# A change to a kernel

A Trainium2 kernel in raw Bass. Each change is traced through the code before it is run; then its result is given, and at the end why.

## The inputs

From the reference program:

~~~python
kernel_name = 'mk_macaron_d2_jaxref_r8_5c6e75'
~~~

The reference program's inputs, by name, type and shape:

~~~text
L0_attn_x: float32 [8, 512, 128]
L0_attn_A: float32 [32, 32]
L0_attn_Bm: float32 [32, 32]
L0_attn_C: float32 [128, 32]
L0_attn_D: float32 [128]
L0_attn_W_in: float32 [32, 128]
L0_attn_b_in: float32 [32]
L0_ffn_gate_w: float32 [8, 128]
L0_ffn_w1: float32 [8, 128, 512]
L0_ffn_b1: float32 [8, 512]
L0_ffn_w2: float32 [8, 512, 128]
L0_ffn_b2: float32 [8, 128]
L1_attn_w_qkv: float32 [128, 384]
L1_attn_w_out: float32 [128, 128]
L1_ffn_ln_gamma: float32 [128]
L1_ffn_ln_beta: float32 [128]
L1_ffn_mu: float32 [128, 16, 16]
L1_ffn_scale: float32 [1]
L1_ffn_w1: float32 [16, 128, 32]
L1_ffn_b1: float32 [16, 32]
L1_ffn_w2: float32 [16, 32, 128]
L1_ffn_b2: float32 [16, 128]
~~~

## The kernel

This version passes the check below. Parts that the changes do not touch are left out, as marked.

~~~python
from contextlib import ExitStack
import itertools
import concourse.bass as bass
import numpy as np
from concourse import mybir
F32 = mybir.dt.float32
BF16 = mybir.dt.bfloat16
I32 = mybir.dt.int32
ALU = mybir.AluOpType
ACT = mybir.ActivationFunctionType
AX = mybir.AxisListType
P = 128
B, S, D = 8, 512, 128
T = B * S // P
TB = S // P
N = 32
# ... lines 17 to 24 left out
H, DH = 16, 8
Q_PART, K_PART = (0, 0, 1, 0, 2, 1), (0, 1, 0, 2, 0, 1)
STACK = DH * len(Q_PART)
E_AT = (0, 512, 1024, 896)
E_LEN = 1280
BIG = 1e30
MINUS_ONES = float(np.array([0xBF80BF80], np.uint32).view(np.float32)[0])
STACKS = 4
# ... lines 33 to 38 left out
def shape_constants():
# ... lines 40 to 44 left out
    c[:, C_TCOL:C_TCOL + T] = np.arange(T)
# ... lines 46 to 49 left out
    return c
def rotary_constants():
# ... lines 52 to 60 stand in the diff
    return c
def later(i):
    return not isinstance(i, int) or i > 0
def peeled(engine, start, stop, body):
    body(start)
    with engine.Fori(start + 1, stop) as i:
        body(i)
class Chain:
    def __init__(self, engine, sem, n=0):
        self.engine, self.sem, self.n = engine, sem, n
        self.shift = 0
    def mark(self, instruction):
        instruction.then_inc(self.sem, 1)
        self.n += 1
    def sync(self):
        self.engine.wait_ge(self.sem, self.n + self.shift)
    def __call__(self, instruction):
        self.mark(instruction)
        self.sync()
def build(nc, a, consts, rotary, out, xhat_dram, yrow_dram, stages="fsf"):
    ctx = ExitStack()
    with ctx:
        def sb(name, shape, dt=F32):
            return ctx.enter_context(nc.sbuf_tensor(name, shape, dt))
        def sem(name):
            return ctx.enter_context(nc.semaphore(name))
# ... lines 87 to 101 left out
        arena2 = sb("arena2", [P, 10752])
        arena3 = sb("arena3", [P, 2 * TB * E_LEN])
        arena4 = sb("arena4", [P, 8192])
        def carve(area, at, shape, dt=F32):
            n = int(np.prod(shape)) * (2 if dt == BF16 else 4) // 4
            v = area[:, at:at + n]
            if dt != F32:
                v = v.bitcast(dt)
            names = "abcde"[:len(shape)]
            return v.rearrange(f"p ({' '.join(names)}) -> p {' '.join(names)}", **dict(zip(names[1:], shape[1:]))) if len(shape) > 1 else v
# ... lines 112 to 190 left out
        wqkv = sb("wqkv", [P, 3 * D])
        wqk = sb("wqk", [P, 2, P])
        wqk_turned = sb("wqk_turned", [P, 2, P])
        wout = sb("wout", [P, D])
        q_stack = [carve(arena, 2048 * i, (H // 2, S), BF16) for i in range(STACKS)]
        k_stack = [carve(arena2, 2048 * i, (H // 2, S), BF16) for i in range(STACKS)]
        prob_e = [carve(arena3, TB * E_LEN * i, (TB, E_LEN)) for i in range(2)]
        v_aug = [carve(arena4, 2048 * i, (TB, H, 32)) for i in range(2)]
        v_halves = [carve(arena4, 2048 * i, (4 * TB, 2, 2, 32)) for i in range(2)]
        o_t = [carve(arena4, 4096 + 1024 * i, (2, S)) for i in range(2)]
# ... lines 201 to 206 stand in the diff
        m_cut = sb("m_cut", [P, 2, TB, 2, 3, H // 4], BF16)
        m_rows = carve(arena2, 10240, (2, S), BF16)[0:3 * H // 2]
        o_den = sb("o_den", [P, 2 * H])
        o_tok = carve(arena2, 9216, (TB, D))
        o_hd = arena2[:, 9728:9728 + S]
        attw_in, att_w = sem("attw_in"), sem("att_w")
        mixw_in, mix_set = sem("mixw_in"), [sem(f"mix_set{i}") for i in range(4)]
        x_in = [sem(f"x_in{i}") for i in range(4)]
        cst_in, w1_in, w2_in, bias_in, biasrow_in = (sem(n) for n in (
            "cst_in", "w1_in", "w2_in", "bias_in", "biasrow_in"))
        gate_in, scanw_in, a_in = sem("gate_in"), sem("scanw_in"), sem("a_in")
        bf_ready, zeroed, bias_cut, turned_w, placed_w = (sem(n) for n in (
            "bf_ready", "zeroed", "bias_cut", "turned_w", "placed_w"))
        pow_mm, pow_kept, scan_kept = sem("pow_mm"), sem("pow_kept"), sem("scan_kept")
        stored_out, rows_zeroed = sem("stored_out"), sem("rows_zeroed")
        x_done = [sem(f"x_done{i}") for i in range(len(stages) + 1)]
        def mix_loads(sp):
            if "a" in stages:
                sp.dma_start(rot[:], rotary).then_inc(attw_in, 16)
                sp.dma_start(wqkv[:], a["L1_attn_w_qkv"]).then_inc(attw_in, 16)
                for gp, j in itertools.product(range(2), range(4)):
                    rows = a["L1_attn_w_out"].rearrange("(a g e l c) d -> a g l e c d", a=2, g=2, e=2, l=2)[j % 2, gp, j // 2]
                    sp.dma_start(wout[64 * gp + 16 * j:64 * gp + 16 * j + 16], rows).then_inc(attw_in, 16)
# ... lines 230 to 281 left out
        def setup_vector(dve, chain):
# ... lines 283 to 288 left out
            if "f" in stages:
                dve.wait_ge(bias_in, 16)
                v, left = bsplit[:, 0, :], bsplit[:, 1, :]
                part = [bparts[:, r, :] for r in range(3)]
# ... lines 293 to 297 left out
        def scan_setup_scalar(act):
# ... lines 299 to 301 left out
            for j in range(NJ):
                rows = cols = slice(N * j, N * j + N)
# ... lines 304 to 352 left out
        GT = 8
        GROUPS = T // GT
        stat_sem, var_sem, root_sem, ready_sem = sem("stat"), sem("var"), sem("root"), sem("ready")
# ... lines 356 to 361 stand in the diff
                return
            taken.add(("take", n, g))
            stats_chain.engine = dve
            if n == 0:
                dve.wait_ge(x_in[g], 16)
            else:
                dve.wait_ge(x_done[n], GT * g + GT)
            for t in range(GT * g, GT * g + GT):
                nc.vector.bn_stats(half_stats[:, t, :], x[:, t, :]).then_inc(stat_sem, 1)
            dve.wait_ge(stat_sem, T * n + GT * g + GT)
            c = slice(GT * g, GT * g + GT)
            me, m2e, mo, m2o = (half_stats[:, c, k] for k in (1, 2, 4, 5))
            nc.vector.tensor_tensor(st[:, 2, c], me, mo, ALU.add)
            nc.vector.tensor_tensor(st[:, 3, c], me, mo, ALU.subtract)
            stats_chain(nc.vector.tensor_tensor(st[:, 4, c], m2e, m2o, ALU.add))
            nc.vector.tensor_scalar(mean[:, c], st[:, 2, c], 0.5, None, ALU.mult)
            stats_chain(nc.vector.scalar_tensor_tensor(st[:, 5, c], st[:, 3, c], float(P // 4), st[:, 3, c], ALU.mult, ALU.mult))
            stats_chain(nc.vector.tensor_tensor(st[:, 6, c], st[:, 4, c], st[:, 5, c], ALU.add))
            scale, shift = ((1.0 + EPS) / P, EPS * EPS) if stages[n] == "m" else (1.0 / P, EPS)
            nc.vector.tensor_scalar(st[:, 7, c], st[:, 6, c], scale, shift, ALU.mult, ALU.add).then_inc(var_sem, 1)
        def stats_root(act, n, g):
            if n == len(stages) or ("root", n, g) in taken:
                return
            taken.add(("root", n, g))
            c = slice(GT * g, GT * g + GT)
            act.wait_ge(var_sem, GROUPS * n + g + 1)
            nc.scalar.activation(st[:, 8, c], st[:, 7, c], ACT.Sqrt).then_inc(root_sem, 1)
        def stats_finish(dve, n, g):
            if n == len(stages) or ("finish", n, g) in taken:
                return
            taken.add(("finish", n, g))
            c = slice(GT * g, GT * g + GT)
            dve.wait_ge(root_sem, GROUPS * n + g + 1)
            stats_chain(nc.vector.reciprocal(rstd[:, c], st[:, 8, c]))
            nc.vector.scalar_tensor_tensor(shift_by[:, c], mean[:, c], -1.0, rstd[:, c], ALU.mult, ALU.mult).then_inc(ready_sem, 1)
            if n in after_finish:
                after_finish[n](dve, g)
# ... lines 399 to 406 left out
        def wait_normed(engine, s, at, t):
            g, r = t // GT, t % GT
            if g < SHARED:
                engine.wait_ge(s["normed"], at["normed"] + t + 1)
            elif r < TB:
                engine.wait_ge(s["normed"], at["normed"] + GT * SHARED + TB * (g - SHARED) + r + 1)
            else:
                engine.wait_ge(s["normed_v"], at["normed_v"] + TB * (g - SHARED) + r - TB + 1)
        def normalise_vector(dve, n, s, at, g, stored=None, stored_at=None):
            if g < SHARED:
                return
            dve.wait_ge(ready_sem, GROUPS * n + g + 1)
            dve.wait_ge(s["turned"], at["turned"] + GT * g)
# ... lines 420 to 425 left out
        def normalise_scalar(act, n, s, at, stored=None, stored_at=None):
            def tiles(g):
                act.wait_ge(ready_sem, GROUPS * n + g + 1)
                for r in range(GT if g < SHARED else TB):
                    if r % TB == 0 and g:
                        act.wait_ge(s["turned"], at["turned"] + GT * g - TB + r)
# ... lines 432 to 436 left out
                for h in range(2):
                    act.wait_ge(s["turned"], at["turned"] + GT * g + TB * h + TB)
# ... lines 439 to 449 left out
        ffn_sems = {k: sem(f"f_{k}") for k in FFN_COUNTS}
        ffn_rings = {k: [sem(f"f_{k}{i}") for i in range(len(v))] for k, v in RING_COUNTS.items()}
        chains = {"f": 0, "m": 0}
        def ffn(n):
# ... lines 454 to 458 left out
            def sync(sp):
                rows = xhat_dram.rearrange("(t p) d -> p t d", p=P)
                for i in range(GROUPS):
                    for h in range(2):
                        wait_normed(sp, s, at, GT * i + TB * h + TB - 1)
                        sp.dma_start(rows[:, GT * i + TB * h:GT * i + TB * h + TB, :], xh[:, 4 * h:4 * h + 4, :]).then_inc(stored[h], 16)
# ... lines 465 to 471 left out
            def vector(dve):
# ... lines 473 to 480 left out
                top, esum, prob, first, dest, lane, row = (r_t[:, k, :] for k in range(7))
# ... lines 482 to 703 left out
        def scan(n):
# ... lines 705 to 708 left out
            def vector(dve):
                for g in range(2):
                    dve.wait_ge(s["ub_mm"], g + 1)
                    nc.vector.tensor_copy(half(state, g), bank[4 + g][:]).then_inc(s["level_done"], 1)
                for l in range(LEVELS):
                    for g in range(2):
                        dve.wait_ge(s["level_mm"], 2 * l + g + 1)
                        dve.wait_ge(s["level_done"], 2 * l + g + 1)
                        nc.vector.tensor_tensor(half(state, g), half(state, g), bank[6 + g][:], ALU.add).then_inc(s["level_done"], 1)
                for b in range(B):
                    dve.wait_ge(s["y_mm"], b + 1)
                    dve.wait_ge(s["d_added"], b + 1)
                    tiles = x[:, TB * b:TB * b + TB, :].rearrange("p t d -> p (t d)")
                    nc.vector.tensor_tensor(tiles, tiles, bank[4 + b % 4][:], ALU.add).then_inc(x_done[n + 1], TB)
                    if b % 2:
                        stats_after(dve, n + 1, b // 2)
            def half(v, g):
                return v[:, 4 * g:4 * g + 4, :].rearrange("p b c -> p (b c)")
            def gpsimd(pool):
                pool.wait_ge(scanw_in, 16 * (2 + 3 * NJ))
                for b in range(B):
                    wait_normed(pool, s, at, TB * b + TB - 1)
                    tiles = x[:, TB * b:TB * b + TB, :]
                    pool.tensor_tensor(tiles, tiles, d_rep[:].unsqueeze(1).to_broadcast([P, TB, D]), ALU.add).then_inc(s["d_added"], 1)
            def scalar(act):
                normalise_scalar(act, n, s, at)
                act.wait_ge(scanw_in, 16 * (2 + 3 * NJ))
                for g in range(2):
                    act.wait_ge(s["u_mm"], 4 * g + 4)
                    nc.scalar.activation(half(u1, g), bank[2 + g][:], ACT.Identity, bias=b_in[:, 0:1]).then_inc(s["u_kept"], 1)
            def tensor(pe):
                for g in range(2):
                    for i in range(2):
                        for h in range(2):
                            for k in range(TB):
                                wait_normed(pe, s, at, 16 * g + 8 * i + 4 * h + k)
                                pe.transpose(bank[h][:, k * P:k * P + P], xh[:, 4 * h + k, :], ident).then_inc(s["turned"], 1)
# ... lines 746 to 751 left out
                for g in range(2):
                    pe.wait_ge(s["u_kept"], g + 1)
                    pe.matmul(bank[4 + g][:], bm_diag[:], half(u1, g), start=True, stop=True).then_inc(s["ub_mm"], 1)
                for l in range(LEVELS):
                    step = 1 << l
                    for g in range(2):
                        pe.wait_ge(s["level_done"], 2 * l + g + 1)
                        to = bank[6 + g][:].rearrange("p (b c) -> p b c", b=4)
# ... lines 760 to 767 left out
                for b in range(B):
# ... lines 769 to 772 left out
                    if b >= 4:
                        pe.wait_ge(x_done[n + 1], TB * (b - 3))
# ... lines 775 to 782 left out
        mix_sems = {k: sem(f"m_{k}") for k in MIX_COUNTS}
        def mix(n):
            s, at = mix_sems, {k: v * stages[:n].count("m") for k, v in MIX_COUNTS.items()}
            def centre_vector(dve, g):
                dve.wait_ge(ready_sem, GROUPS * n + g + 1)
# ... lines 788 to 790 left out
            def shift_vector(g):
                for b in (2 * g, 2 * g + 1):
                    nc.vector.wait_ge(s["scaled"], at["scaled"] + b + 1)
                    tiles = xn[:, TB * b:TB * b + TB, :]
                    nc.vector.tensor_tensor(tiles, tiles, beta[:].unsqueeze(1).to_broadcast([P, TB, D]), ALU.add).then_inc(s["xn"], 1)
# ... lines 796 to 810 left out
            def vector(dve):
# ... lines 812 to 868 left out
                chains["m"] = chain.n
                if n + 1 == stages.index("a"):
# ... lines 871 to 880 stand in the diff
                for h in range(2):
                    for j in range(2):
                        dve.wait_ge(s["out_mm"], at["out_mm"] + 2 * h + j + 1)
                        nc.vector.tensor_tensor(slot_out[:, h, 4 * j:4 * j + 4, :], bank[2 + 2 * h + j][:].rearrange("p (b d) -> p b d", b=4),
                                                mb2[:, h, :].unsqueeze(1).to_broadcast([P, 4, D]), ALU.add).then_inc(s["out_kept"], 1)
                def residual(b):
                    dve.wait_ge(s["y_mm"], at["y_mm"] + b + 1)
                    for k in range(TB):
                        t = TB * b + k
                        nc.vector.scalar_tensor_tensor(x[:, t, :], bank[Y_BANK[b % 4]][:, k * D:k * D + D], inv_c[:, t:t + 1], x[:, t, :],
                                                       ALU.mult, ALU.add).then_inc(x_done[n + 1], 1)
                if n + 1 in first_batch:
                    residual(0)
                    residual(1)
                    stats_take(dve, n + 1, 0)
                    stats_finish(dve, n + 1, 0)
# ... lines 897 to 912 stand in the diff
                    if b % 2:
                        stats_after(dve, n + 1, b // 2)
            Y_BANK = (6, 0, 1, 4)
            def gpsimd(pool):
                pool.wait_ge(mixw_in, MIXW)
                def scaled(g):
                    for b in (2 * g, 2 * g + 1):
# ... lines 920 to 925 left out
                        pool.tensor_tensor(tiles, tiles, gamma[:].unsqueeze(1).to_broadcast([P, TB, D]), ALU.mult).then_inc(s["scaled"], 1)
                def units(b):
# ... lines 928 to 930 left out
                    if b >= 2:
                        pool.wait_ge(s["turned"], at["turned"] + TB * (b - 1))
# ... lines 933 to 942 left out
            def scalar(act):
                def centre(g):
                    act.wait_ge(ready_sem, GROUPS * n + g + 1)
# ... lines 946 to 958 left out
                def copy_xT(b, h):
                    act.wait_ge(s["turned"], at["turned"] + TB * b + TB)
# ... lines 961 to 1024 left out
            def tensor(pe):
# ... lines 1026 to 1029 left out
                def turn_tokens(b, h):
# ... lines 1031 to 1033 left out
                    for k in range(TB):
                        pe.transpose(bank[0][:, k * P:k * P + P], xh[:, TB * h + k, :], ident).then_inc(s["turned"], 1)
# ... lines 1036 to 1113 left out
                for h in range(2):
                    pe.wait_ge(s["h_gelu"], at["h_gelu"] + MG * (2 * h + 2))
                    for j in range(2):
                        for b in range(4 * j, 4 * j + 4):
                            for g in (2 * h, 2 * h + 1):
                                r = 64 * (g % 2)
                                last = pe.matmul(bank[2 + 2 * h + j][r:r + 64, (b % 4) * D:(b % 4) * D + D],
                                                 hid_diag[:, g, b].rearrange("p q s -> p (q s)"), mw2[:, g, :], start=True, stop=True)
                        last.then_inc(s["out_mm"], 1)
# ... lines 1123 to 1129 stand in the diff
                        for j in range(2):
# ... lines 1131 to 1136 stand in the diff
                "normed misc_mm misc_read max_mm max_read exp_mm "
                "prob masked values sums_mm sums_read m_steps m_rows steps set_up".split())}
            turned_in = [sem(f"a{n}_turned_in{i}") for i in range(2)]
            sines = [sem(f"a{n}_sines{i}") for i in range(2)]
# ... lines 1141 to 1155 stand in the diff
                    JOBS[i].append((slot, step, b))
                JOBS[b] += [(7, "v", b), (9, "m0", b)]
                JOBS[b + 1].append((1, "m1", b))
                JOBS[b + 2] += [(2, "n0", b), (4, "n1", b), (6, "to", b), (8, "wo", b)]
# ... lines 1160 to 1165 left out
            def jobs_at(i, hh):
                return [(step, b, ORDER[step, b]) for slot, step, b in JOBS[i] if slot == hh]
            def maxing(i):
                return 0 <= i < B
            def exp_at(i, hh):
                at = H * i + hh - LAG
# ... lines 1172 to 1179 stand in the diff
            EXP_AT = {0: (0, 0), 1: (1, 0), 3: (1, 3 * P), 2: (2, 0)}
            N_UNITS = 3 * H
            MAX_BANKS, EXP_BANKS = 3, 3
            PAIRS = H // 2
# ... lines 1184 to 1187 left out
            bank_at_tail = (7, 0, 3, 4)
            def group_of(i, hh):
# ... lines 1190 to 1202 stand in the diff
                        pe.wait_ge(s["misc_read"], m)
                    if step == "xt":
                        for k in range(TB):
                            pe.wait_ge(s["normed"], TB * b + k + 1)
                            last = pe.transpose(to[:, k * P:k * P + P], xh[:, 4 * (b % 2) + k, :], ident)
                    elif step[0] in "ps":
                        w = wqk if step[0] == "p" else wqk_turned
# ... lines 1210 to 1213 left out
                    elif step[0] == "m":
                        half = int(step[1])
                        pe.wait_ge(s["m_steps"], 4 * (2 * b + half + 1))
# ... lines 1217 to 1231 left out
                def maxima(b, hh, unit, k, last):
                    number = 3 * (H * b + hh) + unit
                    to = bank[number % MAX_BANKS]
                    a, h = max_head(hh)
                    rows = slice(64 * a, 64 * a + STACK)
# ... lines 1237 to 1243 left out
                def exponents(b, hh, k):
# ... lines 1245 to 1249 left out
                    rows = slice(64 * a, 64 * a + STACK + 3)
# ... lines 1251 to 1254 left out
                def sums(b, g, blocks):
# ... lines 1256 to 1261 left out
                    for k in blocks:
                        for j in range(4):
                            a, h = exp_head(4 * g + j)
                            last = pe.matmul(bank[6][32 * j:32 * j + 32, k * P:], v_aug[b % 2][:, k, HALF * a + h, :],
                                             prob_e[g % 2][:, j, E_AT[k]:E_AT[k] + S - k * P], start=(k == 0 and g % 2 == 0), stop=(k == TB - 1 and g % 2 == 1))
                    if blocks[-1] == TB - 1:
                        last.then_inc(s["sums_mm"], 1)
                def side(i, hh, turn):
                    found = group_of(i, hh)
                    if found and (hh % 4, turn) in SUM_AT:
                        sums(*found, SUM_AT[hh % 4, turn])
# ... lines 1273 to 1291 stand in the diff
                                pe.wait_ge(m_in[eh // HALF], 32 * (eb + 1))
                            exponents(eb, eh, 0)
# ... lines 1294 to 1305 left out
                        if ex:
                            exponents(eb, eh, 2)
# ... lines 1308 to 1314 stand in the diff
                    head = HALF * a + h
                    for unit, blocks in enumerate(MAX_UNITS):
                        number = 3 * (H * b + hh) + unit
# ... lines 1318 to 1328 left out
                def cut_maxima(b, half, step):
# ... lines 1330 to 1332 left out
                    if step == 0:
                        dve.wait_ge(s["max_read"], 3 * (H * b + HALF * half + HALF))
# ... lines 1335 to 1343 left out
                        m_steps.mark(nc.vector.tensor_tensor(c[2], m_left[:], c[1], ALU.subtract))
                def job(step, b, m):
# ... lines 1346 to 1352 stand in the diff
                        dve.sem_inc(s["misc_read"], 1)
                    elif step[0] == "n":
                        half = int(step[1])
                        if b == B - 1 and half:
                            dve.wait_ge(s["misc_read"], m)
                        dve.wait_ge(s["misc_mm"], m + 1)
                        got = bank[misc_bank(m)][:].rearrange("p (n e c) -> p n e c", e=2, c=16)
                        steps(nc.vector.reciprocal(o_den[:].rearrange("p (n e) -> p n e", e=2), got[:, :, :, DH]))
                        nc.vector.tensor_tensor(o_tok[:, 2 * half:2 * half + 2, :].rearrange("p k (n e c) -> p (k n) e c", e=2, c=DH), got[:, :, :, 0:DH],
                                                o_den[:].rearrange("p (n e) -> p n e", e=2).unsqueeze(3).to_broadcast([P, 16, 2, DH]),
                                                ALU.mult).then_inc(s["misc_read"], 1)
                    elif step == "wo":
                        dve.wait_ge(s["misc_mm"], m + 1)
                        tiles = x[:, TB * b:TB * b + TB, :]
# ... lines 1367 to 1379 stand in the diff
                        def after_unit(unit):
                            if hh == HALF:
                                cut_maxima(i, 0, unit + 1)
                            elif hh == 0 and i:
                                cut_maxima(i - 1, 1, unit + 1)
                        if maxing(i):
# ... lines 1386 to 1391 left out
                        for step, b, m in jobs_at(i, hh):
                            job(step, b, m)
                stats_after(dve, n + 1, GROUPS - 1)
            def scalar(act):
# ... lines 1396 to 1403 stand in the diff
                                             scale=rstd[:, t:t + 1]).then_inc(s["normed"], 1)
                def exponentials(b, hh):
                    g, j = hh // 4, hh % 4
                    for unit, (first, last) in enumerate(((0, S), (S, 2 * S), (2 * S, 2 * S + 2 * P))):
                        number = N_UNITS * b + 3 * hh + unit
                        act.wait_ge(s["exp_mm"], number + 1)
                        nc.scalar.activation(prob_e[g % 2][:, j, first:last], bank[MAX_BANKS + number % EXP_BANKS][:, 0:last - first],
                                             ACT.Exp, scale=DH ** -0.5).then_inc(s["prob"], 1)
                def job(step, b, m):
                    if step == "xt":
                        act.wait_ge(s["misc_mm"], m + 1)
                        nc.scalar.copy(xT[:, b % 2, :], bank[misc_bank(m)][:]).then_inc(s["misc_read"], 1)
                    elif step[0] == "p":
                        r = int(step[1])
                        act.wait_ge(s["misc_mm"], m + 1)
                        if b:
                            act.wait_ge(turned_in[r], 6 * b)
                        nc.scalar.copy(raw[:, r, :], bank[misc_bank(m)][:]).then_inc(raw_in[r], 1)
                        act.wait_ge(raw_in[r], b + 1)
                        act.sem_inc(s["misc_read"], 1)
                    elif step[0] == "m":
                        half = int(step[1])
                        act.wait_ge(s["misc_mm"], m + 1)
                        if b:
                            act.wait_ge(m_in[half], 32 * b)
                        nc.scalar.copy(m_rows[:, half, :], bank[misc_bank(m)][0:3 * HALF, :].bitcast(BF16)[:, 0:S]).then_inc(s["m_rows"], 1)
                        act.wait_ge(s["m_rows"], 2 * b + half + 1)
# ... lines 1431 to 1437 stand in the diff
                        act.wait_ge(s["values"], 2 * b + 2)
                        act.sem_inc(s["misc_read"], 1)
                    elif step == "to":
                        act.wait_ge(s["misc_mm"], m + 1)
                        nc.scalar.copy(o_hd[:], bank[misc_bank(m)][:]).then_inc(s["misc_read"], 1)
                stats_root(act, n, 0)
                act.wait_ge(ready_sem, GROUPS * n + 1)
                normalise(0)
# ... lines 1446 to 1457 stand in the diff
                        if hh == 8 and i >= 0 and i + 2 < B:
                            normalise(i + 2)
# ... lines 1460 to 1466 left out
                        if hh % 4 == 3 and group_of(i, hh):
                            b, g = group_of(i, hh)
                            if g % 2:
                                act.wait_ge(s["sums_mm"], TB * b + g + 1)
# ... lines 1471 to 1494 stand in the diff
                    for head in (j, j + 1):
                        blocks = prob_e[g % 2][:, head, 0:E_AT[2] + P].rearrange("p (k c) -> p k c", c=P)[:, 0:9:4, :]
                        pool.affine_select(blocks, blocks, pattern=[[0, 3], [1, P]], compare_op=ALU.is_ge, fill=0.0,
                                           base=0, channel_multiplier=-1)
# ... lines 1499 to 1506 stand in the diff
                        causal(i - 1, 1)
                    if keys_next:
                        rotate(pool, pool, i + 1, 1, 0, 2)
# ... lines 1510 to 1520 left out
                    if i + 2 < B:
                        rotate(pool, pool, i + 2, 0, 0, 3)
                    if i < B:
                        causal(i, 0)
# ... lines 1525 to 1531 stand in the diff
                        engine.wait_ge(turned_in[m], 6 * b + op)
                    if op == 0:
                        engine.wait_ge(raw_in[m], b + 1)
# ... lines 1535 to 1542 stand in the diff
                    elif op == 3:
                        issue.tensor_tensor(part[1], v, part[0], ALU.subtract).then_inc(turned_in[m], 1)
                    elif op == 4:
                        issue.tensor_tensor(v, v, part[0], ALU.subtract).then_inc(turned_in[m], 1)
# ... lines 1547 to 1589 stand in the diff
        block = ctx.enter_context(nc.Block())
        @block.sync
        def _(sp):
            load_sync(sp)
            for part in parts:
                part["sync"](sp)
            to = out.rearrange("b (k p) d -> p (b k) d", p=P)
            for g in range(GROUPS):
                sp.wait_ge(x_done[len(stages)], GT * g + GT)
                sp.dma_start(to[:, GT * g:GT * g + GT, :], x[:, GT * g:GT * g + GT, :]).then_inc(stored_out, 16)
            sp.wait_ge(stored_out, 16 * GROUPS)
# ... lines 1601 to 1606 left out
        def _(dve):
            for g in range(GROUPS):
                stats_after(dve, 0, g)
            setup_vector(dve, Chain(dve, sem("setup_v")))
# ... lines 1611 to 1623 left out
def kernel(**inputs):
# ... lines 1625 to 1632 left out
    xhat_dram = nc.dram_tensor("xhat_rows", (B * S, D), F32).ap()
# ... lines 1634 to 1636 left out
~~~

## The check

Each version is built for the chip and then run in the instruction-level simulator with its race detector on. The run must end, and the outputs must be finite and agree with the reference within bounds. A version can fail by a data race, a semaphore race, a deadlock, NaN or inf, wrong values, a read of memory that it has not written, or a refusal by the build. The simulator fills memory that was never written with NaN and refuses most reads of bytes that still belong to an earlier tile. The race detector takes semaphore waits and drains, with what follows from them, as order. Queue order serves between TensorE's matmuls and transposes, except in the row-tile case below; on another engine it does not order a compute instruction's write after an earlier compute instruction's read, whatever the distance. It also counts as data races, when nothing orders them, two engines on one PSUM bank and 32-partition quadrant, reads included; two matmuls from different row tiles of one tiling mode into one bank and quadrant; and two Pool instructions in which different Q7 cores both read or both write the same 16 partitions, the cores being counted from each operand's start partition. A wait on an engine's compute instruction covers its earlier compute instructions. Most reads of SBUF or PSUM bytes last written under another tensor's name are refused, padding included.

## Change 1, to the kernel above

~~~diff
--- before.py
+++ after.py
@@ -52,9 +52,9 @@
     c = np.zeros((P, R_ALL), np.float32)
     inv_freq = (1.0 / np.float32(10000.0) ** (np.arange(0, DH, 2, dtype=np.float32) / DH)).astype(np.float32)
     freqs = np.arange(S, dtype=np.float32)[None, :] * inv_freq[:, None]
-    dim = (np.arange(P) // (H // 2)) % DH % (DH // 2)
+    dim = (np.arange(P) // (H // 4)) % DH % (DH // 2)
     c[:, R_COS:R_COS + S] = np.cos(freqs)[dim]
-    upper = (np.arange(P) // (H // 2)) % DH >= DH // 2
+    upper = (np.arange(P) // (H // 4)) % DH >= DH // 2
     c[:, R_SIN:R_SIN + S] = np.sin(freqs)[dim] * np.where(upper, 1, -1)[:, None]
     p = np.arange(P)
     c[:, R_MQ + S - P:R_MQ + S] = np.where(p[None, :] > p[:, None], -BIG, 0)
@@ -201,6 +201,8 @@
         raw = sb("raw", [P, 2, S])
         swapped = carve(arena2, 8192, (2, S))
         swapped_first = carve(arena3, 8192, (2, S))
+        swapped_second = carve(arena3, 9216, (2, S))
+        cut_second = carve(arena3, 6144, (2, 3, S), BF16)
         cut = sb("cut", [P, 2, 3, S], BF16)
         row_max = sb("row_max", [P, 2, TB, H])
         m_left = sb("m_left", [P, TB, 2, H // 4])
@@ -356,6 +358,7 @@
         stats_chain = Chain(None, sem("stats_v"))
         after_finish = {}
         first_batch = {}
+        leftover = {}
         taken = set()
         def stats_take(dve, n, g):
             if n == len(stages) or ("take", n, g) in taken:
@@ -871,10 +874,10 @@
                     dve.wait_ge(attw_in, 16 * 10)
                     nc.vector.tensor_copy(ident_bf[:], ident)
                     for m in range(2):
-                        w = wqkv[:, m * D:m * D + D].rearrange("p (a h d) -> p a d h", a=2, d=DH)
-                        for half in range(2):
-                            nc.vector.tensor_copy(wqk[:, m, :].rearrange("p (a d h) -> p a d h", a=2, d=DH)[:, half], w[:, half])
-                            turned = wqk_turned[:, m, :].rearrange("p (a d h) -> p a d h", a=2, d=DH)[:, half]
+                        w = wqkv[:, m * D:m * D + D].rearrange("p (a h d) -> p a d h", a=4, d=DH)
+                        for half in range(4):
+                            nc.vector.tensor_copy(wqk[:, m, :].rearrange("p (a d h) -> p a d h", a=4, d=DH)[:, half], w[:, half])
+                            turned = wqk_turned[:, m, :].rearrange("p (a d h) -> p a d h", a=4, d=DH)[:, half]
                             nc.vector.tensor_copy(turned[:, 0:DH // 2], w[:, half, DH // 2:])
                             last = nc.vector.tensor_copy(turned[:, DH // 2:], w[:, half, 0:DH // 2])
                     last.then_inc(att_w, 1)
@@ -897,16 +900,14 @@
                     residual(2)
                     residual(3)
                     stats_take(dve, n + 1, 1)
-                    first_batch[n + 1]["vector"](dve)
+                    first_batch[n + 1]["vector"](dve, 0)
                     residual(4)
                     residual(5)
+                    first_batch[n + 1]["vector"](dve, 1)
+                    residual(6)
+                    first_batch[n + 1]["vector"](dve, 2)
                     stats_finish(dve, n + 1, 1)
-                    stats_take(dve, n + 1, 2)
-                    stats_finish(dve, n + 1, 2)
-                    residual(6)
-                    residual(7)
-                    stats_take(dve, n + 1, 3)
-                    stats_finish(dve, n + 1, 3)
+                    leftover[n + 1] = residual
                     return
                 for b in range(B):
                     residual(b)
@@ -1123,7 +1124,7 @@
                 pe.wait_ge(s["out_kept"], at["out_kept"] + 4)
                 for b in range(B):
                     if b == 5 and n + 1 in first_batch:
-                        first_batch[n + 1]["tensor"](pe)
+                        first_batch[n + 1]["tensor"](pe, 0)
                     if b >= 4:
                         pe.wait_ge(x_done[n + 1], TB * (b - 3))
                     for k in range(TB):
@@ -1131,6 +1132,8 @@
                             last = pe.matmul(bank[Y_BANK[b % 4]][:, k * D:k * D + D], combT[:, j, b, k * P:k * P + P], slot_out[:, j, b, :],
                                              start=(j == 0), stop=(j == 1))
                     last.then_inc(s["y_mm"], 1)
+                if n + 1 in first_batch:
+                    first_batch[n + 1]["tensor"](pe, 1)
             return dict(sync=lambda sp: None, vector=vector, scalar=scalar, tensor=tensor, gpsimd=gpsimd)
         def attention(n):
             s = {k: sem(f"a{n}_{k}") for k in (
@@ -1141,15 +1144,19 @@
             raw_in = [sem(f"a{n}_raw_in{i}") for i in range(2)]
             stack_in = [sem(f"a{n}_stack_in{i}") for i in range(2)]
             m_in = [sem(f"a{n}_m_in{i}") for i in range(2)]
+            stack_begun = [sem(f"a{n}_stack_begun{i}") for i in range(2)]
+            stack_rest = [sem(f"a{n}_stack_rest{i}") for i in range(2)]
             HALF, QUARTER = H // 2, H // 4
             BODIES = range(-1, B + 2)
-            STACK_DMAS = 16 * 2 * len(Q_PART)
+            FOURS_IN = 16 * 2 * len(Q_PART)
+            def stacks_landed(b):
+                return 2 * FOURS_IN * b
             LAG = 12
             JOBS = {i: [] for i in BODIES}
             for b in range(B):
-                steps_in = ("xt", "p1", "s1", "p0", "s0") if b == 0 else ("xt", "p0", "s0", "p1", "s1")
+                steps_in = ("xt", "p1", "s1", "p0", "s0") if b < 2 else ("xt", "p0", "s0", "p1", "s1")
                 if b < 2:
-                    at_body, at_slot = ((-1,) * 5, (0, 1, 2, 3, 4)) if b == 0 else ((-1, 0, 0, 0, 0), (5, 0, 1, 2, 3))
+                    at_body, at_slot = (-1,) * 5, tuple(range(5 * b, 5 * b + 5))
                 else:
                     at_body, at_slot = (b - 2,) * 5, (10, 11, 12, 13, 14)
                 for step, i, slot in zip(steps_in, at_body, at_slot):
@@ -1172,8 +1179,8 @@
                 return divmod(at, H) if 0 <= at < H * B else None
             def misc_bank(m):
                 first_tail = ORDER["n0", B - 1]
-                if m < 6:
-                    return (7, 2, 3, 5, 7, 5)[m]
+                if m < 10:
+                    return (7, 2, 3, 5, 7, 5, 2, 3, 7, 5)[m]
                 return bank_at_tail[m - first_tail] if m >= first_tail else 7
             SUM_AT = {(1, 2): (0,), (2, 1): (1,), (3, 1): (2, 3)}
             MAX_UNITS = ((3,), (2, 0), (1,))
@@ -1190,13 +1197,18 @@
                 at = (H * i + hh - LAG) // 4 - 1
                 return divmod(at, TB) if 0 <= at < TB * B else None
             def swapped_of(b):
-                return swapped if b else swapped_first
+                return (swapped_first, swapped_second, swapped)[min(b, 2)]
+            def cut_of(b):
+                return cut_second if b == 1 else cut
             FIRST = [found for hh in range(5) for found in jobs_at(-1, hh)]
-            def tensor(pe, only_first=False):
+            SECOND = [found for hh in range(5, 10) for found in jobs_at(-1, hh)]
+            def tensor(pe, ahead=None):
                 def job(step, b, m):
                     to = bank[misc_bank(m)]
                     if 1 <= m < 5:
                         pe.wait_ge(s["misc_read"], 1)
+                    elif 6 <= m < 10:
+                        pe.wait_ge(s["misc_read"], 6)
                     elif m == ORDER["n1", B - 1]:
                         pe.wait_ge(s["max_read"], 3 * H * B)
                     elif m and not ORDER["n1", B - 1] < m < ORDER["to", B - 1]:
@@ -1273,19 +1285,26 @@
                     if turn == (1 if hh % 2 == 0 else 2):
                         for step, b, m in jobs_at(i, hh):
                             job(step, b, m)
-                if only_first:
+                if ahead is not None:
                     pe.wait_ge(att_w, 1)
-                    for step, b, m in FIRST:
+                    for step, b, m in (FIRST, SECOND)[ahead]:
                         job(step, b, m)
                     return
-                job(*jobs_at(-1, 5)[0])
-                pe.wait_ge(x_done[n], T)
+                pe.wait_ge(x_done[n], T - TB)
+                pe.wait_ge(s["misc_read"], 10)
+                for m in range(2):
+                    pe.wait_ge(stack_begun[m], FOURS_IN)
                 for i in BODIES[1:]:
-                    if maxing(i):
+                    if i and maxing(i):
                         for m in range(2):
-                            pe.wait_ge(stack_in[m], STACK_DMAS * (i + 1))
+                            pe.wait_ge(stack_in[m], stacks_landed(i))
                     for hh in range(H):
                         mx, ex = maxing(i), exp_at(i, hh)
+                        if (i, hh) == (0, HALF):
+                            for m in range(2):
+                                pe.wait_ge(stack_rest[m], FOURS_IN)
+                        if (i, hh) == (0, LAG):
+                            pe.wait_ge(x_done[n], T)
                         if ex:
                             eb, eh = ex
                             if eh % HALF == 0:
@@ -1308,7 +1327,7 @@
                         if mx:
                             maxima(i, hh, 2, 1, True)
                         side(i, hh, 2)
-            def vector(dve, only_first=False):
+            def vector(dve, ahead=None):
                 steps = Chain(dve, s["steps"])
                 def row_maxima(b, hh, after_unit):
                     a, h = max_head(hh)
@@ -1346,7 +1365,7 @@
                     if step[0] == "s":
                         r = int(step[1])
                         dve.wait_ge(s["misc_mm"], m + 1)
-                        if b:
+                        if b >= 2:
                             dve.wait_ge(turned_in[r], 6 * b)
                         nc.vector.tensor_tensor(swapped_of(b)[:, r, :], bank[misc_bank(m)][:], sin, ALU.mult).then_inc(sines[r], 1)
                         dve.wait_ge(sines[r], b + 1)
@@ -1367,13 +1386,23 @@
                         nc.vector.tensor_tensor(tiles, tiles, bank[misc_bank(m)][:].rearrange("p (k d) -> p k d", k=TB), ALU.add).then_inc(x_done[n + 1], TB)
                         dve.wait_ge(x_done[n + 1], TB * (b + 1))
                         dve.sem_inc(s["misc_read"], 1)
-                if only_first:
+                if ahead == 0:
                     for step, b, m in FIRST:
                         job(step, b, m)
                     rotate(dve, nc.vector, 0, 0, 0, 6)
                     return
+                if ahead:
+                    job(*SECOND[2 * ahead])
+                    return
                 for i in BODIES[1:]:
                     for hh in range(H):
+                        if (i, hh) == (0, 10):
+                            leftover[n](B - 1)
+                        if (i, hh) in ((0, 13), (0, 15)):
+                            stats_take(dve, n, 2 + (hh - 13) // 2)
+                        if (i, hh) == (1, 4):
+                            stats_finish(dve, n, 2)
+                            stats_finish(dve, n, 3)
                         if (i, hh) == (B, 9):
                             for g in range(GROUPS - 1):
                                 stats_after(dve, n + 1, g)
@@ -1396,8 +1425,8 @@
                 def normalise(b):
                     if b >= 2:
                         act.wait_ge(s["misc_mm"], ORDER["xt", b - 2] + 1)
-                    if b == 2:
-                        act.wait_ge(ready_sem, GROUPS * n + GROUPS)
+                    if b in (2, 4):
+                        act.wait_ge(ready_sem, GROUPS * n + (2 if b == 2 else GROUPS))
                     for k in range(TB):
                         t = TB * b + k
                         nc.scalar.activation(xh[:, TB * (b % 2) + k, :], x[:, t, :], ACT.Identity, bias=shift_by[:, t:t + 1],
@@ -1431,7 +1460,7 @@
                         act.sem_inc(s["misc_read"], 1)
                     elif step == "v":
                         act.wait_ge(s["misc_mm"], m + 1)
-                        act.wait_ge(s["set_up"], SET_UP)
+                        act.wait_ge(s["set_up"], VALUES_SET_UP)
                         values = bank[misc_bank(m)][:].rearrange("p (n e l d) -> p n e l d", e=2, l=2, d=DH)
                         for e in range(2):
                             nc.scalar.copy(v_halves[b % 2][:, :, e, :, 16 * e:16 * e + DH], values[:, :, e]).then_inc(s["values"], 1)
@@ -1446,12 +1475,14 @@
                 for step, b, m in FIRST:
                     job(step, b, m)
                 stats_root(act, n, 1)
-                stats_root(act, n, 2)
                 normalise(1)
-                stats_root(act, n, 3)
-                job(*jobs_at(-1, 5)[0])
+                for step, b, m in SECOND:
+                    job(step, b, m)
                 for i in BODIES[1:]:
                     for hh in range(H):
+                        if (i, hh) == (1, 1):
+                            stats_root(act, n, 2)
+                            stats_root(act, n, 3)
                         if (i, hh) == (B, 12):
                             for g in range(GROUPS - 1):
                                 stats_root(act, n + 1, g)
@@ -1471,24 +1502,25 @@
                                 nc.scalar.copy(o_t[b % 2][:, g // 2, :], bank[6][:]).then_inc(s["sums_read"], 1)
                         for step, b, m in jobs_at(i, hh):
                             job(step, b, m)
-            SET_UP = 10
+            VALUES_SET_UP = 6
+            def stack_set_up(b):
+                return VALUES_SET_UP + 2 * (b + 1)
             def gpsimd(pool):
+                setup = Chain(pool, s["set_up"])
+                for i in range(2):
+                    setup(pool.memset(v_aug[i][:], 0.0))
+                    for e in range(2):
+                        setup(pool.memset(v_halves[i][:, :, e, :, 16 * e + DH:16 * e + DH + 1], 1.0))
                 if n and stages[n - 1] == "m":
                     pool.wait_ge(mix_sems["h_mm"], MG * stages[:n].count("m"))
                 elif n:
                     pool.wait_ge(x_done[n], T)
                 pool.wait_ge(zeroed, 2)
-                setup = Chain(pool, s["set_up"])
-                for first, many in ((0, 1), (1, STACKS - 1)):
+                def constant_rows(b):
                     for rows in (slice(32, 64), slice(96, 128)):
-                        setup(pool.memset(arena2[rows, 2048 * first:2048 * (first + many)], MINUS_ONES))
-                    if first == 0:
-                        rotate(pool, pool, 0, 1, 0, 6)
-                        pool.wait_ge(turned_in[1], 6)
-                for i in range(2):
-                    setup(pool.memset(v_aug[i][:], 0.0))
-                    for e in range(2):
-                        setup(pool.memset(v_halves[i][:, :, e, :, 16 * e + DH:16 * e + DH + 1], 1.0))
+                        setup(pool.memset(arena2[rows, 2048 * b:2048 * (b + 1)], MINUS_ONES))
+                constant_rows(0)
+                constant_rows(1)
                 def causal(b, pair):
                     pool.wait_ge(s["prob"], N_UNITS * b + 6 * pair + 6)
                     g, j = pair // 2, 2 * (pair % 2)
@@ -1499,8 +1531,12 @@
                     short = prob_e[g % 2][:, j:j + 2, E_AT[3]:E_AT[3] + P]
                     pool.affine_select(short, short, pattern=[[0, 2], [1, P]], compare_op=ALU.is_ge, fill=0.0,
                                        base=0, channel_multiplier=-1).then_inc(s["masked"], 1)
-                for m in range(2):
-                    rotate(pool, pool, 1, m, 0, 6)
+                rotate(pool, pool, 0, 1, 0, 6)
+                rotate(pool, pool, 1, 1, 0, 6)
+                rotate(pool, pool, 1, 0, 0, 6)
+                pool.wait_ge(turned_in[0], 12)
+                constant_rows(2)
+                constant_rows(3)
                 for i in range(B + 1):
                     keys_next = 1 if i >= 1 and i + 1 < B else 0
                     if i:
@@ -1525,7 +1561,7 @@
                     if i + 2 < B:
                         rotate(pool, pool, i + 2, 0, 3, 6)
             def rotate(engine, issue, b, m, first, last):
-                part = [cut[:, m, r, :] for r in range(3)]
+                part = [cut_of(b)[:, m, r, :] for r in range(3)]
                 v, w = raw[:, m, :], swapped_of(b)[:, m, :]
                 for op in range(first, last):
                     if op:
@@ -1535,8 +1571,8 @@
                         issue.tensor_tensor(v, v, cos, ALU.mult).then_inc(turned_in[m], 1)
                     elif op == 1:
                         engine.wait_ge(sines[m], b + 1)
-                        if b:
-                            engine.wait_ge(stack_in[m], STACK_DMAS * b)
+                        if b >= 2:
+                            engine.wait_ge(stack_in[m], stacks_landed(b - 1))
                         issue.tensor_tensor(part[0], v, w, ALU.add).then_inc(turned_in[m], 1)
                     elif op == 2:
                         issue.tensor_tensor(v, v, w, ALU.add).then_inc(turned_in[m], 1)
@@ -1547,43 +1583,47 @@
                     else:
                         issue.tensor_tensor(part[2], v, part[1], ALU.subtract).then_inc(turned_in[m], 1)
             PART_READY = (2, 4, 6)
-            def stack_part(engine, b, m, part):
+            def stack_part(engine, b, m, part, fours=(0, 1)):
                 engine.wait_ge(turned_in[m], 6 * b + PART_READY[part])
-                if b == 1:
-                    engine.wait_ge(s["set_up"], 4)
+                if b < STACKS:
+                    engine.wait_ge(s["set_up"], stack_set_up(b))
                 if part == 0 and b >= STACKS:
                     engine.wait_ge(s["exp_mm"], N_UNITS * (b - STACKS + 1))
                 to, parts = ((q_stack, Q_PART), (k_stack, K_PART))[m]
                 for r in range(len(parts)):
                     if parts[r] == part:
-                        for a in range(2):
-                            engine.dma_start(to[b % STACKS][64 * a + DH * r:64 * a + DH * r + DH, :, :],
-                                             cut[64 * a:64 * a + 64, m, part, :]).then_inc(stack_in[m], 16)
+                        for a, u in itertools.product(range(2), fours):
+                            first = 64 * a + 32 * u
+                            landed = (stack_begun, stack_rest)[u] if b == 0 else stack_in
+                            engine.dma_start(to[b % STACKS][64 * a + DH * r:64 * a + DH * r + DH, QUARTER * u:QUARTER * u + QUARTER, :],
+                                             cut_of(b)[first:first + 32, m, part, :]).then_inc(landed[m], 16)
             def sync(sp):
-                sp.wait_ge(s["set_up"], 2)
                 def maximum(b, half):
                     sp.wait_ge(s["m_rows"], 2 * b + 1 + half)
                     for a in range(2):
                         sp.dma_start(q_stack[b % STACKS][64 * a + STACK:64 * a + STACK + 3, QUARTER * half:QUARTER * half + QUARTER, :],
                                      m_rows[3 * QUARTER * a:3 * QUARTER * a + 3 * QUARTER, half, :]).then_inc(m_in[half], 16)
+                for fours in ((0,), (1,)):
+                    for part in range(3):
+                        for m in (1, 0):
+                            stack_part(sp, 0, m, part, fours)
                 for part in range(3):
-                    for m in (1, 0):
-                        stack_part(sp, 0, m, part)
-                for m in range(2):
-                    for part in range(3):
-                        stack_part(sp, 1, m, part)
+                    stack_part(sp, 1, 1, part)
+                maximum(0, 0)
+                for part in range(3):
+                    stack_part(sp, 1, 0, part)
                 for i in BODIES[1:]:
                     if 1 <= i <= B:
                         maximum(i - 1, 1)
                     if i >= 1 and i + 1 < B:
                         for part in range(3):
                             stack_part(sp, i + 1, 1, part)
-                    if 0 <= i < B:
+                    if 1 <= i < B:
                         maximum(i, 0)
                     if i + 2 < B:
                         for part in range(3):
                             stack_part(sp, i + 2, 0, part)
-            first_batch[n] = dict(tensor=lambda pe: tensor(pe, True), vector=lambda dve: vector(dve, True))
+            first_batch[n] = dict(tensor=tensor, vector=vector)
             return dict(sync=sync, vector=vector, scalar=scalar, tensor=tensor, gpsimd=gpsimd)
         kinds = {"f": ffn, "s": scan, "m": mix, "a": attention}
         parts = [kinds[k](n) for n, k in enumerate(stages)]
~~~

### Trace

1. The diff, in order.
- `rotary_constants`: cos/sin rows follow `(p // (H // 4)) % DH`.
- Buffers: `swapped_second` (arena3 9216) and `cut_second` (arena3 6144, bf16) are added.
- `leftover` dict is added.
- `wqk`/`wqk_turned` packing goes from two head groups to four.
- Mix vector: `residual(7)` and the stats of groups 2 and 3 are deferred; two s jobs of batch 1 are pulled in.
- Mix tensor: SECOND jobs are issued after y of b=7.
- Attention: `stack_begun`/`stack_rest`, `FOURS_IN`, `stacks_landed`, batch 1 slots 5..9 of body -1, `misc_bank` for m<10.
- PE, DVE and ACT: waits on x_done, misc_read and ready_sem; stats at (0,13), (0,15), (1,1), (1,4).
- Pool: the v memsets come first, constant rows are split per stack, rotations reordered.
- `rotate`, `stack_part` and SP order, with DMAs per quarter.

2. Layout. H=16, DH=8. Partition p holds group p//32, d=(p//4)%8, h=p%4. The weight view `(a h d) -> a d h` with a=4 gives 4 heads by 8 dims, so 32 rows per group, matching `(p // 4) % 8` in the tables. `stack_part` copies `cut[first:first+32]`, first=64a+32u, to 8 rows by heads 4u..4u+3 of half a. Source heads are 4(2a+u)+h = 8a+4u+h, the same heads. Both sides hold 32*512 elements. Closed.

3. Sizes. arena3 is 2*4*1280 = 10240 words. `swapped_second` takes 1024, ending at 10240. `cut_second` takes 2*3*512/2 = 1536, ending at 7680. No new SBUF tensor is made.

4. misc numbering. m0..m4 use banks 7,2,3,5,7; m5..m9 use 5,2,3,7,5. m5 waits misc_read 5, which needs all reads of m0..m4. m6..m9 wait 6, which also needs m5's read. Bank 2 (m6) was read by m1, bank 3 by m2, bank 7 by m4, bank 5 by m5. Before body 0 the PE waits misc_read 10, then m10 waits 10 again. No mixture of ACT and DVE increments meets a wait early, since each value is the full total possible when the PE first waits for it.

5. Y banks are 6,0,1,4, so SECOND's banks do not touch those that `residual(6)` (bank 1) and `residual(7)` (bank 4) read. In body 0 maxima use banks 0..2; `x_done[n] >= T - TB` = 28 covers residuals 0..6. Bank 4 is first an exponent bank at (0,12), where the PE waits x_done 32. Bank 6 for sums comes later. Bank conflict closed.

6. Deadlock among DVE, ACT and PE? DVE after `residual(5)` waits misc_mm 8. PE needs y for b=6 and 7, which wait x_done 12 and 16, both done; then xt of b=1 needs normed 8. ACT runs `stats_root(n,1)` (var from `stats_take(n+1,1)`, before), then `normalise(1)`, on group 0. ACT's p1 waits turned_in[1]>=6, Pool's rotate(0,1), fed by sines[1]=1 from FIRST. p0 waits turned_in[0]>=6 from the DVE's rotate. `stats_finish(1)` waits a root already issued. At (0,12) PE waits for the DVE's (0,10), which needs maxima below 10 and y of b=7, which the PE issued earlier. No cycle.

7. Stats. Groups hold 8 tiles, so batches 2 and 3 need group 1 (ready +2), batches 4 onward groups 2 and 3 (ready +4). `normalise(2)` is at (0,8), after `stats_finish(1)`. Takes at (0,13) and (0,15) compute `2 + (hh-13)//2` = 2, 3. Roots at ACT (1,1), finishes at DVE (1,4), `normalise(4)` at (2,8). Take 3 waits x_done 32, supplied at (0,10).

8. Stack counts. FOURS_IN = 16*2*6 = 192. Batch 0 gives stack_begun 192 and stack_rest 192 per m. Batch 1 gives 6*2*2*16 = 384 on stack_in, equal to stacks_landed(1). At body i PE waits 384i. Batch 2's DMAs follow rotate's wait on 384, so they cannot fill batch 1's count.

9. Does rotate of batch 2 overwrite `cut` while batch 0's DMAs still read it? Its wait, stack_in>=384, counts only batch 1's increments. But op 0 waits raw_in[m]>=3, fed by ACT after PE's p job of batch 2 in body 0, slots 10..14. PE waited stack_begun before body 0 and stack_rest at (0,8), both m. That chain reaches Pool. Closed by `pe.wait_ge(stack_rest[m], FOURS_IN)`.

10. `cut_second` against other uses of arena3. It is written by Pool after sines>=2, thus after misc_mm 8 and every y matmul on the PE. Its DMAs end before PE's stack_in 384 at i=1. prob_e[1] (5120..10240) is first written for head 4, at (1,0), after exp_mm from beyond that wait. `swapped_second` was read by rotate ops 1 and 2, before the DMAs of parts 1 and 2. Closed.

11. Heads 0..3 of each half before stack_rest. Maxima for hh<8 must use h<4. `max_head` is left out, but `maximum(b, half)` stores QUARTER heads per a for each half of hh, and `cut_maxima(i, 0, ...)` runs at hh == HALF, which agrees with it.

12. set_up: six v memsets give 6 = VALUES_SET_UP; rows of stacks 0..3 end at 8, 10, 12, 14 = stack_set_up(b). SP waits this for b<4, so the memset of rows 32..63 precedes DMA rows 32..47, and rows 48..50 keep -1. `constant_rows(2)` follows turned_in[0]>=12, which needs no later SP item. No deadlock.

13. SP order: batch 0, batch 1 keys, `maximum(0,0)`, batch 1 queries. m_rows 1 comes from ACT at (0,9), after PE passes stack_rest, already issued. PE at i=1 waits queries issued afterwards. Pool's rotate(2,0) waits stack_in[0] 384, also then available.

14. Memsets moved early: `v_aug`/`v_halves` (arena4 0..4096) now precede the h_mm wait. Do earlier stages still read those bytes? The arena4 carves of the mix are in left-out lines, so this cannot be decided. Likewise `constant_rows(1)` (arena2 2048..4096) now needs h_mm only, where it once followed turned_in[1]>=6; a buffer such as `hid_diag`, read after h_mm, would clash if carved there, also unseen. `constant_rows(2)` and (3) remain behind a rotation. For `inv_c`, read by the late `residual(7)`, its place is unseen too.

15. xT and swapped reuse: v of batch 0 at (0,7) precedes xt of batch 2 at (0,10), so xT[:,0] is read before it is rewritten. `swapped` first serves batch 2, with turned_in>=12. Dict use: `leftover[n]` is set by mix's vector before attention's vector is traced; `ahead=None` takes the full path.

16. Weighing. No printed line yields a fault. The riskiest visible access, batch 2's write of `cut` over batch 0's DMA reads, is closed by PE's stack_rest and stack_begun waits. What remains is a possible race in the early memsets, on unseen carves. The forecast is a pass.

Verdict before the run: it passes the check (chance of passing: 70 in 100).

### Result

The version passed the check. It also gave the right result on a Trainium2 chip.

## Why change 1 passed

A near version failed with a data race:

~~~text
RaceCondition: Serialization hazard (Pool instruction with Q7 core 2 writing SBUF partitions 32-47 then Pool instruction with Q7 core 0 writing SBUF partitions 32-47): the earlier instruction is Pool instruction #219 and engine Pool is only synchronized with Pool instructions through #218 when the current instruction issues; two Q7 cores both reading, or both writing, the same 16 SBUF partitions at the same time can corrupt data and hang the Pool engine (seen on trn2 hardware). Make the Pool engine wait for the earlier instruction's completion before it issues the current one.
Earlier instruction:
[cut]
~~~

From that version to this one:

~~~diff
--- before.py
+++ after.py
@@ -1146,9 +1146,10 @@
             m_in = [sem(f"a{n}_m_in{i}") for i in range(2)]
             stack_begun = [sem(f"a{n}_stack_begun{i}") for i in range(2)]
+            stack_rest = [sem(f"a{n}_stack_rest{i}") for i in range(2)]
             HALF, QUARTER = H // 2, H // 4
             BODIES = range(-1, B + 2)
             FOURS_IN = 16 * 2 * len(Q_PART)
             def stacks_landed(b):
-                return FOURS_IN * (2 * b + 1)
+                return 2 * FOURS_IN * b
             LAG = 12
             JOBS = {i: [] for i in BODIES}
@@ -1302,5 +1303,5 @@
                         if (i, hh) == (0, HALF):
                             for m in range(2):
-                                pe.wait_ge(stack_in[m], stacks_landed(0))
+                                pe.wait_ge(stack_rest[m], FOURS_IN)
                         if (i, hh) == (0, LAG):
                             pe.wait_ge(x_done[n], T)
@@ -1534,4 +1535,5 @@
                 rotate(pool, pool, 1, 1, 0, 6)
                 rotate(pool, pool, 1, 0, 0, 6)
+                pool.wait_ge(turned_in[0], 12)
                 constant_rows(2)
                 constant_rows(3)
@@ -1593,5 +1595,5 @@
                         for a, u in itertools.product(range(2), fours):
                             first = 64 * a + 32 * u
-                            landed = stack_begun if b == 0 and u == 0 else stack_in
+                            landed = (stack_begun, stack_rest)[u] if b == 0 else stack_in
                             engine.dma_start(to[b % STACKS][64 * a + DH * r:64 * a + DH * r + DH, QUARTER * u:QUARTER * u + QUARTER, :],
                                              cut_of(b)[first:first + 32, m, part, :]).then_inc(landed[m], 16)
~~~

The place where it could most easily break is the Pool queue at `rotate(pool, pool, 1, 0, 0, 6)` followed by `constant_rows(2)`. The last rotate op writes all 128 partitions from start 0, so Q7 core 2 writes partitions 32-47. The first memset writes `arena2[rows, ...]` with rows 32 to 63, so core 0 writes partitions 32-47.

The rule comes from the message and the stated check: two Pool instructions in which different cores write the same 16 partitions need a wait, whatever the columns. `pool.wait_ge(turned_in[0], 12)` supplies it: 6 increments from the DVE's batch 0 rotation, 6 from Pool's batch 1, the last being op 5.

The near version lacks that line. Its message names core 2 then core 0 on 32-47, with instruction #219 unfinished; #219 is likely that op 5. The kernel before the change had `pool.wait_ge(turned_in[1], 6)` between its rotation and its memsets. Around `constant_rows(0)` and `constant_rows(1)` the `setup` chain waits after every memset.

The near version also counted batch 0's second quarters and batch 1 on one `stack_in`, so batch 1 completions could meet the `stacks_landed(0)` wait (192). `stack_rest` removes this. The message does not speak of it, and no run shown here tests it alone.

The trace in hindsight. The forecast was right. Step 9, with the counts of step 8, closes a real risk through `stack_rest`. The Pool core hazard was never tested: step 12 quotes `turned_in[0]>=12` for deadlock alone, and step 14 says only that the rows "remain behind a rotation".

Step 14 is false in "now needs h_mm only": `pool.wait_ge(zeroed, 2)` and the `setup` chain's waits also stand before `constant_rows(1)`.

Step 11 rests on the left-out `max_head`, step 14 on unseen carves of arena2 and arena4. The pass settles both doubts for the checker, and the correct chip run shows right values.

To carry over. When Pool memsets on a partition slice are moved behind full-height Pool instructions, count the Q7 cores from each operand's start partition and look for a wait on the last instruction in between. When DMAs of a second batch are added in flight, check that they cannot fill the count of a wait for the first batch: give that wait its own semaphore, for instance, or let the second batch's DMAs follow a wait on that count, as batch 2's do here.
